# A change to a kernel

A Trainium2 kernel in raw Bass. Each change is traced through the code before it is run; then its result is given, and at the end why.

## The inputs

From the reference program:

~~~python
kernel_name = 'mk_audio_tower_d1_tok_audfeat512_r4_bc9121'
~~~

The reference program's inputs, by name, type and shape:

~~~text
x: float32 [64, 375, 8]
L0_tok_W: float32 [128, 128]
L0_tok_b: float32 [128]
L0_attn_gamma: float32 [128]
L0_attn_beta: float32 [128]
L0_attn_w_qkv: float32 [128, 384]
L0_attn_res_kernel: float32 [8, 1, 33, 1]
L0_attn_w_out: float32 [128, 128]
L0_attn_b_out: float32 [128]
L0_ffn_gate_w: float32 [128, 8]
L0_ffn_gate_b: float32 [8]
L0_ffn_w1: float32 [8, 128, 256]
L0_ffn_b1: float32 [8, 256]
L0_ffn_w2: float32 [8, 256, 128]
L0_ffn_b2: float32 [8, 128]
~~~

## The kernel

This version passes the check below.

~~~python
import concourse.bass as bass
from concourse import mybir
from contextlib import ExitStack
F32 = mybir.dt.float32
U32 = mybir.dt.uint32
ALU = mybir.AluOpType
ACT = mybir.ActivationFunctionType
AX = mybir.AxisListType
RMAX = bass.bass_isa.ReduceOp.max
B, L, C = 64, 375, 8
PATCH, STRIDE = 16, 8
D = PATCH * C
NP = (L - PATCH) // STRIDE + 1
HEADS, DH = 8, 16
M = D // 2
PAD = -NP % M
KER = 33
ITERS = 6
EXPERTS, HID = 8, 256
EPS = 1e-5
NS = NP + 1
HALF = 64
BB = 8
UN = BB // 2
BLOCKS = B // BB
TT = 120
TILES = BB * NP // TT
BT = TILES * TT
BTP = BT + 8
GR = 4
SL = 2 * UN
NY = NS + DH
BW = SL * NS
PADW = float(PAD) ** 0.5
LAM = 3.0625
MU = LAM / 3.5
S_SCALE = 1.0 / (3.5 * LAM)
T_OUT = 0.6875 * LAM / MU
T_IN = 0.84375 / T_OUT
O_PY = 0.84375 / LAM
O_WY = -0.6875 / MU
O_WWY = -0.25 / MU ** 2
CN_ME, CN_MO, CN_ROW, CN_COL, CN_EPS, CN_IOTA, CN_W = 128, 129, 130, 131, 132, 133, 144
def wait(eng, sem, value):
    if isinstance(value, int) and value <= 0:
        return
    eng.wait_ge(sem, value)
def wait_apart(eng, met, *waits):
    waits = [(s, v if isinstance(v, int) else eng.to_reg(v)) for s, v in waits]
    eng.wait_ge(*met)
    for s, v in waits:
        wait(eng, s, v)
class Steps:
    def __init__(self, eng, sem, per, met):
        self.eng, self.sem, self.per, self.met, self.base, self.k = eng, sem, per, met, 0, 0
    def start(self, block):
        self.base, self.k = block * self.per, 0
    def done(self, ins, apart=False):
        ins.then_inc(self.sem, 1)
        self.k += 1
        if apart:
            wait_apart(self.eng, self.met, (self.sem, self.base + self.k))
        else:
            self.eng.wait_ge(self.sem, self.base + self.k)
    def end(self):
        assert self.k == self.per, self.k
def patch_pieces():
    out = []
    for b in range(BB):
        n = 0
        while n < NP:
            t, p = divmod(b * NP + n, TT)
            c = min(NP - n, TT - p)
            out.append((t, p, b, n, c))
            n += c
    return out
def tower(nc, x, tok_w, tok_b, gamma, beta, w_qkv, res_k, w_out, b_out, gate_w, gate_b, w1, b1, w2, b2,
          consts, scratch, out):
    ctx = ExitStack()
    with ctx:
        def sb(name, shape, dt=F32):
            return ctx.enter_context(nc.sbuf_tensor(name, shape, dt))
        def sem(name):
            return ctx.enter_context(nc.semaphore(name))
        bank = [ctx.enter_context(nc.psum_tensor(f"bank{i}", [128, 512], F32)) for i in range(8)]
        cn = sb("cn", [128, CN_W])
        ident = cn[:, 0:128]
        tokw_sb = sb("tokw_sb", [D, D])
        tokb_sb = sb("tokb_sb", [128, D])
        bout_sb = sb("bout_sb", [128, D])
        gam_sb = sb("gam_sb", [D, 1])
        bet_sb = sb("bet_sb", [D, 1])
        wqkv_sb = sb("wqkv_sb", [D, 3 * D])
        wout_sb = sb("wout_sb", [D, D])
        kraw = sb("kraw", [HEADS, KER])
        kpad = sb("kpad", [HEADS, 2 * NP + 1])
        band = sb("band", [128, HEADS, NS])
        bands = sb("bands", [128, HEADS, NS])
        gw_sb = sb("gw_sb", [D, EXPERTS])
        gb_sb = sb("gb_sb", [128, EXPERTS])
        w1_sb = sb("w1_sb", [D, EXPERTS, HID])
        w2_sb = sb("w2_sb", [128, 2 * EXPERTS, D])
        b1_rows = sb("b1_rows", [2 * EXPERTS, 128])
        b1_sb = sb("b1_sb", [128, 2 * EXPERTS])
        b2_sb = sb("b2_sb", [EXPERTS, D])
        resid = sb("resid", [TT, BLOCKS * TILES, D])
        vals = sb("vals", [128, BLOCKS * UN, D])
        gram = sb("gram", [128, BLOCKS * GR * SL, NY])
        colsum = sb("colsum", [128, BLOCKS * GR * SL])
        rowsum = sb("rowsum", [128, BLOCKS * GR * SL])
        pat = sb("pat", [TT, TILES, D])
        patT = sb("patT", [D, BTP])
        h0 = sb("h0", [TT, TILES, D])
        h0b = sb("h0b", [TT, TILES, D])
        x1 = sb("x1", [TT, TILES, D])
        nm = sb("nm", [TT, TILES, D])
        stats = sb("stats", [TT, TILES, 6])
        mv = sb("mv", [TT, TILES, 2])
        sd = sb("sd", [TT, TILES])
        rstd = sb("rstd", [TT, TILES])
        normT = sb("normT", [D, BB, HALF])
        qeo = sb("qeo", [D, BB, 2, NS])
        kT = sb("kT", [D, BB, NS])
        E = [sb(f"E{i}", [128, SL, NS]) for i in range(2)]
        X = [sb(f"X{i}", [128, SL, HALF]) for i in range(2)]
        XT = [sb(f"XT{i}", [128, SL, NY]) for i in range(2)]
        mx = [sb(f"mx{i}", [128, SL]) for i in range(2)]
        r0 = sb("r0", [128, SL])
        cs0 = sb("cs0", [128, SL])
        rs = [sb(f"rs{i}", [128, SL]) for i in range(2)]
        ri = [sb(f"ri{i}", [128, SL]) for i in range(2)]
        rx = [sb(f"rx{i}", [128, SL]) for i in range(2)]
        cmax = sb("cmax", [128, 1])
        den = sb("den", [128, 2])
        den2 = sb("den2", [128, 2])
        dprod = sb("dprod", [128, 1])
        drec = sb("drec", [128, 1])
        lamc = sb("lamc", [128, 1])
        P = [sb(f"P{g}", [128, SL, NY]) for g in range(GR)]
        W = [sb(f"W{g}", [128, SL, NS]) for g in range(GR)]
        T = [sb(f"T{g}", [128, SL, NS]) for g in range(GR)]
        U = [sb(f"U{g}", [128, SL, DH]) for g in range(GR)]
        WY = [sb(f"WY{g}", [128, SL, DH]) for g in range(GR)]
        U2 = [sb(f"U2{g}", [128, SL, DH]) for g in range(GR)]
        vblk = sb("vblk", [128, UN, D])
        O = sb("O", [128, UN, D])
        OT = sb("OT", [D, BTP])
        xn = nm
        stats2, mv2, sd2, rstd2 = stats, mv, sd, rstd
        xnT = sb("xnT", [D, BTP])
        lg = sb("lg", [TT, TILES, EXPERTS])
        top = sb("top", [TT, TILES, 8])
        topi = sb("topi", [TT, TILES, 8], U32)
        topf = sb("topf", [TT, TILES, 8])
        oh1 = sb("oh1", [TT, TILES, EXPERTS])
        oh2 = sb("oh2", [TT, TILES, EXPERTS])
        dl = sb("dl", [TT, TILES, EXPERTS])
        ex = sb("ex", [TT, TILES, EXPERTS])
        em = sb("em", [TT, TILES, EXPERTS])
        es = sb("es", [TT, TILES])
        er = sb("er", [TT, TILES])
        wt = sb("wt", [TT, TILES, EXPERTS])
        wT = sb("wT", [EXPERTS, BTP])
        hT = [[sb(f"hT{i}{f}", [128, BTP]) for f in range(2)] for i in range(2)]
        acc = sb("acc", [TT, TILES, D])
        outb = sb("outb", [TT, TILES, D])
        s_cn, s_wa, s_wb, s_wc = sem("s_cn"), sem("s_wa"), sem("s_wb"), sem("s_wc")
        s_kraw, s_kpad, s_scr, s_band, s_bands = sem("s_kraw"), sem("s_kpad"), sem("s_scr"), sem("s_band"), sem("s_bands")
        s_init, s_psum = sem("s_init"), sem("s_psum")
        s_pat, s_pt, s_patT, s_h, s_h0 = sem("s_pat"), sem("s_pt"), sem("s_patT"), sem("s_h"), sem("s_h0")
        s_mv, s_sd, s_x1, s_res = sem("s_mv"), sem("s_sd"), sem("s_x1"), sem("s_res")
        s_nm, s_nt, s_normT = sem("s_nm"), sem("s_nt"), sem("s_normT")
        s_q, s_k, s_v, s_qk, s_vals, s_vx = sem("s_q"), sem("s_k"), sem("s_v"), sem("s_qk"), sem("s_vals"), sem("s_vx")
        s_s, s_sub, s_ex, s_norm, s_x = sem("s_s"), sem("s_sub"), sem("s_ex"), sem("s_norm"), sem("s_x")
        s_xt, s_xte, s_g, s_gram, s_cs = sem("s_xt"), sem("s_xte"), sem("s_g"), sem("s_gram"), sem("s_cs")
        s_d1, s_d2, s_hb = sem("s_d1"), sem("s_d2"), sem("s_hb")
        s_den, s_den2, s_lamc, s_dd, s_dmax, s_es = (sem("s_den"), sem("s_den2"), sem("s_lamc"), sem("s_dd"),
                                                      sem("s_dmax"), sem("s_es"))
        s_p = [sem(f"s_p{g}") for g in range(GR)]
        s_pp = [sem(f"s_pp{g}") for g in range(GR)]
        s_w = [sem(f"s_w{g}") for g in range(GR)]
        s_t = [sem(f"s_t{g}") for g in range(GR)]
        s_ww = [sem(f"s_ww{g}") for g in range(GR)]
        s_u = [sem(f"s_u{g}") for g in range(GR)]
        s_wy = [sem(f"s_wy{g}") for g in range(GR)]
        s_wye = [sem(f"s_wye{g}") for g in range(GR)]
        s_wwy = [sem(f"s_wwy{g}") for g in range(GR)]
        s_u2 = [sem(f"s_u2{g}") for g in range(GR)]
        s_o = [sem(f"s_o{g}") for g in range(GR)]
        s_vb, s_conv, s_ot, s_OT, s_pr, s_h1 = sem("s_vb"), sem("s_conv"), sem("s_ot"), sem("s_OT"), sem("s_pr"), sem("s_h1")
        s_b1t, s_b1 = sem("s_b1t"), sem("s_b1")
        s_mv2, s_sd2, s_xn, s_xnt, s_xnT = sem("s_mv2"), sem("s_sd2"), sem("s_xn"), sem("s_xnt"), sem("s_xnT")
        s_gt, s_dl, s_exg, s_wt, s_wtt, s_wT, s_b2, s_acc = (sem("s_gt"), sem("s_dl"), sem("s_exg"), sem("s_wt"),
                                                            sem("s_wtt"), sem("s_wT"), sem("s_b2"), sem("s_acc"))
        s_up, s_hT, s_dn, s_mix, s_d3, s_d4, s_out = (sem("s_up"), sem("s_hT"), sem("s_dn"), sem("s_mix"), sem("s_d3"),
                                               sem("s_d4"), sem("s_out"))
        N_WA, N_WB, N_WC = 6, 2, 6
        halves = [(0, NS), (HALF, HALF + NS)]
        pieces = patch_pieces()
        block = ctx.enter_context(nc.Block())
        def over_blocks(eng, body):
            body(0)
            with eng.Fori(1, BLOCKS - 1) as blk:
                body(blk)
            body(BLOCKS - 1)
        def rows3(ap, blk, n):
            return ap[:, bass.ds(blk * n, n), :]
        @block.sync
        def _(sp):
            def load_patches(blk):
                wait(sp, s_pt, blk)
                for t, p, b, n, c in pieces:
                    src = bass.AP(tensor=x.tensor, offset=(blk * BB + b) * (L * C) + n * STRIDE * C,
                                  ap=[[STRIDE * C, c], [1, D]])
                    sp.dma_start(pat[p:p + c, t, :], src).then_inc(s_pat, 16)
            load_patches(0)
            sp.dma_start(kraw[:, :], res_k.rearrange("h a k b -> h (a k b)")).then_inc(s_kraw, 16)
            sp.wait_ge(s_kpad, 2)
            sp.dma_start(scratch[:, :], kpad[:, :]).then_inc(s_scr, 16)
            sp.wait_ge(s_scr, 16)
            for lo, _ in halves:
                src = bass.AP(tensor=scratch.tensor, offset=0, ap=[[1, NS], [2 * NP + 1, HEADS], [1, NS]])
                sp.dma_start(band[lo:lo + NS, :, :], src).then_inc(s_band, 16)
            load_patches(1)
            with sp.Fori(2, BLOCKS) as blk:
                load_patches(blk)
            out_rows = out.rearrange("b n d -> (b n) d")
            def store(blk):
                sp.wait_ge(s_mix, 8 * blk + 8)
                sp.dma_start(out_rows[bass.ds(blk * BT, BT), :].rearrange("(t p) d -> p t d", p=TT),
                             outb[:, :, :]).then_inc(s_out, 16)
            store(0)
            with sp.Fori(1, BLOCKS) as blk:
                store(blk)
            sp.wait_ge(s_out, 16 * BLOCKS)
        @block.gpsimd
        def _(pool):
            pool.dma_start(gw_sb[:, :], gate_w).then_inc(s_wc, 16)
            pool.dma_start(gb_sb[:, :], gate_b.partition_broadcast(128)).then_inc(s_wc, 16)
            pool.dma_start(w1_sb[:, :, :], w1.rearrange("e h f -> h e f")).then_inc(s_wc, 16)
            pool.dma_start(w2_sb[:, :, :], w2.rearrange("e (c f) h -> f (e c) h", c=2)).then_inc(s_wc, 16)
            pool.dma_start(b1_rows[:, :], b1.rearrange("e (c f) -> (e c) f", c=2)).then_inc(s_wc, 16)
            pool.dma_start(b2_sb[:, :], b2).then_inc(s_wc, 16)
            for t in (normT[:, :, :], X[0][:, :, :], X[1][:, :, :], patT[:, BT:BTP], xnT[:, BT:BTP], OT[:, BT:BTP],
                      wT[:, BT:BTP], hT[0][0][:, BT:BTP], hT[0][1][:, BT:BTP], hT[1][0][:, BT:BTP],
                      hT[1][1][:, BT:BTP]):
                pool.memset(t, 0.0).then_inc(s_init, 1)
            def residual(blk):
                pool.wait_ge(s_h0, blk + 1)
                pool.tensor_tensor(out=h0b[:, :, :], in0=h0[:, :, :],
                                   in1=bout_sb[0:TT, :].unsqueeze(1).broadcast_to([TT, TILES, D]),
                                   op=ALU.add).then_inc(s_hb, 1)
                pool.wait_ge(s_hb, blk + 1)
                pool.wait_ge(s_x1, blk + 1)
                pool.tensor_tensor(out=rows3(resid, blk, TILES), in0=h0b[:, :, :], in1=x1[:, :, :],
                                   op=ALU.add).then_inc(s_res, 1)
            def values(blk, g):
                i = blk * GR + g
                pool.wait_ge(s_vals, blk + 1)
                wait(pool, s_g, i - 1)
                src = vals[:, bass.ds(blk * UN, UN), 2 * DH * g:2 * DH * (g + 1)]
                pool.tensor_copy(XT[g % 2][:, :, NS:NY].rearrange("p (u a) d -> p u a d", a=2),
                                 src.rearrange("p u (a d) -> p u a d", a=2)).then_inc(s_vx, 1)
            def scale_rows(blk, g):
                i = blk * GR + g
                pool.wait_ge(s_norm, i + 1)
                wait(pool, s_xt, i - 1)
                pool.tensor_tensor(out=X[g % 2][:, :, 0:NS], in0=E[g % 2][:, :, :],
                                   in1=rx[g % 2][:, :].unsqueeze(2).broadcast_to([128, SL, NS]),
                                   op=ALU.mult).then_inc(s_x, 1)
                pool.tensor_tensor(out=rowsum[:, bass.ds(i * SL, SL)], in0=rs[g % 2][:, :],
                                   in1=ri[g % 2][:, :], op=ALU.mult).then_inc(s_d2, 1)
            pool.wait_ge(s_init, 11)
            pool.wait_ge(s_wa, 16 * N_WA)
            residual(0)
            def body(blk, more=True):
                values(blk, 0)
                scale_rows(blk, 0)
                values(blk, 1)
                scale_rows(blk, 1)
                values(blk, 2)
                if more:
                    residual(blk + 1)
                scale_rows(blk, 2)
                values(blk, 3)
                scale_rows(blk, 3)
            body(0)
            with pool.Fori(1, BLOCKS - 1) as blk:
                body(blk)
            body(BLOCKS - 1, False)
            pool.wait_ge(s_den, 2)
            pool.partition_all_reduce(den2[:, :], den[:, :], 128, RMAX).then_inc(s_den2, 1)
            def block_values(blk):
                wait(pool, s_conv, blk)
                pool.tensor_copy(vblk[:, :, :], rows3(vals, blk, UN)).then_inc(s_vb, 1)
            block_values(0)
            with pool.Fori(1, BLOCKS) as blk:
                block_values(blk)
        @block.scalar
        def _(act):
            act.dma_start(cn[:, :], consts).then_inc(s_cn, 16)
            act.dma_start(tokw_sb[:, :], tok_w).then_inc(s_wa, 16)
            act.dma_start(tokb_sb[:, :], tok_b.partition_broadcast(128)).then_inc(s_wa, 16)
            act.dma_start(bout_sb[:, :], b_out.partition_broadcast(128)).then_inc(s_wa, 16)
            act.dma_start(gam_sb[:, :], gamma.unsqueeze(1)).then_inc(s_wa, 16)
            act.dma_start(bet_sb[:, :], beta.unsqueeze(1)).then_inc(s_wa, 16)
            act.dma_start(wqkv_sb[:, :], w_qkv).then_inc(s_wa, 16)
            act.dma_start(wout_sb[:, :], w_out).then_inc(s_wb, 16)
            def patches(blk):
                act.wait_ge(s_pt, blk + 1)
                wait(act, s_h, blk)
                act.activation(patT[:, 0:BT], bank[0][:, 0:BT], ACT.Copy).then_inc(s_patT, 1)
            def root(blk, j):
                act.wait_ge(s_mv, 2 * blk + j + 1)
                act.activation(sd[:, :], mv[:, :, 1], ACT.Sqrt, bias=cn[0:TT, CN_EPS:CN_EPS + 1]).then_inc(s_sd, 1)
            def normed(blk):
                act.wait_ge(s_nt, blk + 1)
                wait(act, s_v, blk)
                act.activation(normT[:, :, 1:NS], bank[0][:, 0:BT].rearrange("p (b n) -> p b n", b=BB),
                               ACT.Identity, bias=bet_sb[:, 0:1], scale=gam_sb[:, 0:1]).then_inc(s_normT, 1)
            def qkv(blk):
                q = bank[2][:, 0:BW].rearrange("p (b n) -> p b n", b=BB)
                act.wait_ge(s_q, blk + 1)
                act.activation(qeo[:, :, 0, :], q, ACT.Copy, scale=cn[:, CN_ME:CN_ME + 1]).then_inc(s_qk, 1)
                act.activation(qeo[:, :, 1, :], q, ACT.Copy, scale=cn[:, CN_MO:CN_MO + 1]).then_inc(s_qk, 1)
                act.wait_ge(s_k, blk + 1)
                act.activation(kT[:, :, :], bank[3][:, 0:BW].rearrange("p (b n) -> p b n", b=BB),
                               ACT.Copy).then_inc(s_qk, 1)
                act.wait_ge(s_v, blk + 1)
                act.activation(rows3(vals, blk, UN), bank[0][:, :].rearrange("p (u d) -> p u d", u=UN),
                               ACT.Copy).then_inc(s_vals, 1)
            def exps(blk, g):
                act.wait_ge(s_sub, blk * GR + g + 1)
                act.activation(E[g % 2][:, :, :], E[g % 2][:, :, :], ACT.Exp).then_inc(s_ex, 1)
            def xt_out(blk, g):
                i = blk * GR + g
                act.wait_ge(s_xt, i + 1)
                wait(act, s_cs, i - 1)
                wait(act, s_g, i - 1)
                act.activation(XT[g % 2][:, :, 0:NS],
                               bank[6][:, :].rearrange("p (s n) -> p s n", s=SL)[:, :, 0:NS],
                               ACT.Copy).then_inc(s_xte, 1)
            def gram_out(blk, g):
                i = blk * GR + g
                act.wait_ge(s_g, i + 1)
                act.activation(rows3(gram, i, SL), bank[7][:, 0:SL * NY].rearrange("p (s n) -> p s n", s=SL),
                               ACT.Copy).then_inc(s_gram, 1)
            act.wait_ge(s_cn, 16)
            act.wait_ge(s_wa, 16 * N_WA)
            act.wait_ge(s_init, 11)
            patches(0)
            root(0, 0)
            root(0, 1)
            normed(0)
            def body(blk, more=True):
                qkv(blk)
                exps(blk, 0)
                if more:
                    patches(blk + 1)
                exps(blk, 1)
                xt_out(blk, 0)
                if more:
                    root(blk + 1, 0)
                gram_out(blk, 0)
                xt_out(blk, 1)
                exps(blk, 2)
                gram_out(blk, 1)
                if more:
                    root(blk + 1, 1)
                exps(blk, 3)
                xt_out(blk, 2)
                gram_out(blk, 2)
                xt_out(blk, 3)
                if more:
                    normed(blk + 1)
                gram_out(blk, 3)
            body(0)
            with act.Fori(1, BLOCKS - 1) as blk:
                body(blk)
            body(BLOCKS - 1, False)
            act.wait_ge(s_b1t, 1)
            act.activation(b1_sb[:, :], bank[1][:, 0:2 * EXPERTS], ACT.Copy).then_inc(s_b1, 1)
            act.wait_ge(s_lamc, 1)
            def first_p(blk):
                for g in range(GR):
                    i = blk * GR + g
                    wait(act, s_wy[g], blk)
                    src = rows3(gram, i, SL)
                    act.activation(P[g][:, :, 0:NS], src[:, :, 0:NS], ACT.Copy, scale=lamc[:, 0:1]).then_inc(s_p[g], 1)
                    act.activation(P[g][:, :, NS:NY], src[:, :, NS:NY], ACT.Copy).then_inc(s_p[g], 1)
            def attention_rows(blk):
                act.wait_ge(s_ot, blk + 1)
                act.activation(OT[:, 0:BT].rearrange("p (b n) -> p b n", b=BB),
                               bank[4][:, :].rearrange("p (b n) -> p b n", b=BB)[:, :, 1:NS],
                               ACT.Copy).then_inc(s_OT, 1)
            def b_body(blk, before=True):
                first_p(blk)
                if before:
                    attention_rows(blk - 1)
                for g in range(GR):
                    act.wait_ge(s_wy[g], blk + 1)
                    act.activation(WY[g][:, :, :], bank[g][:, 0:SL * DH].rearrange("p (s d) -> p s d", s=SL),
                                   ACT.Copy).then_inc(s_wye[g], 1)
            b_body(0, False)
            with act.Fori(1, BLOCKS) as blk:
                b_body(blk)
            attention_rows(BLOCKS - 1)
            def root2(blk):
                act.wait_ge(s_mv2, blk + 1)
                act.activation(sd2[:, :], mv2[:, :, 1], ACT.Sqrt, bias=cn[0:TT, CN_EPS:CN_EPS + 1]).then_inc(s_sd2, 1)
            def xn_out(blk):
                act.wait_ge(s_xnt, blk + 1)
                act.activation(xnT[:, 0:BT], bank[0][:, 0:BT], ACT.Copy).then_inc(s_xnT, 1)
            def relus(blk, e):
                for f in range(2):
                    j = blk * 16 + 2 * e + f
                    act.wait_ge(s_up, j + 1)
                    wait(act, s_dn, blk * 8 + e - 1)
                    act.activation(hT[e % 2][f][:, 0:BT], bank[4 + f][:, 0:BT], ACT.Relu,
                                   bias=b1_sb[:, 2 * e + f:2 * e + f + 1]).then_inc(s_hT, 1)
            root2(0)
            xn_out(0)
            def c_body(blk, more=True):
                relus(blk, 0)
                act.wait_ge(s_dl, blk + 1)
                act.activation(ex[:, :, :], dl[:, :, :], ACT.Exp).then_inc(s_exg, 1)
                relus(blk, 1)
                act.wait_ge(s_wtt, blk + 1)
                act.activation(wT[:, 0:BT], bank[2][0:EXPERTS, 0:BT], ACT.Copy).then_inc(s_wT, 1)
                for e in range(2, 6):
                    relus(blk, e)
                if more:
                    root2(blk + 1)
                relus(blk, 6)
                relus(blk, 7)
                if more:
                    xn_out(blk + 1)
            c_body(0)
            with act.Fori(1, BLOCKS - 1) as blk:
                c_body(blk)
            c_body(BLOCKS - 1, False)
        @block.vector
        def _(dve):
            for bk in bank:
                dve.memset(bk[:, :], 0.0).then_inc(s_psum, 1)
            dve.memset(kpad[:, :], 0.0).then_inc(s_kpad, 1)
            dve.wait_ge(s_kraw, 16)
            dve.wait_ge(s_kpad, 1)
            first = NP - KER // 2
            dve.tensor_copy(kpad[:, first:first + KER], kraw[:, :]).then_inc(s_kpad, 1)
            a1 = Steps(dve, s_d1, 4, (s_cn, 16))
            a2 = Steps(dve, s_dd, 4 * 6, (s_cn, 16))
            dve.wait_ge(s_cn, 16)
            dve.wait_ge(s_wa, 16 * N_WA)
            def ln_stats(src, st, m, chain):
                for t in range(TILES):
                    ins = dve.bn_stats(st[:, t, :], src(t))
                chain.done(ins, True)
                for t in range(TILES):
                    ins = dve.bn_aggr(m[:, t, :], st[:, t, :])
                return ins
            def ln_apply(dst, src, m, r):
                for t in range(TILES):
                    ins = dve.tensor_scalar(dst[:, t, :], src(t), m[:, t, 0:1], r[:, t:t + 1],
                                            ALU.subtract, ALU.mult)
                return ins
            def embed(blk):
                a1.start(blk)
                dve.wait_ge(s_h, blk + 1)
                wait(dve, s_res, blk)
                dve.tensor_tensor(out=h0[:, :, :],
                                  in0=bank[1][0:TT, 0:TILES * D].rearrange("p (t d) -> p t d", t=TILES),
                                  in1=tokb_sb[0:TT, :].unsqueeze(1).broadcast_to([TT, TILES, D]),
                                  op=ALU.add).then_inc(s_h0, 1)
                dve.wait_ge(s_h0, blk + 1)
                ln_stats(lambda t: h0[:, t, :], stats, mv, a1).then_inc(s_mv, 1)
            def first_norm(blk):
                dve.wait_ge(s_sd, 2 * blk + 1)
                a1.done(dve.reciprocal(rstd[:, :], sd[:, :]))
                ln_apply(x1, lambda t: h0[:, t, :], mv, rstd).then_inc(s_x1, 1)
                dve.wait_ge(s_x1, blk + 1)
                ln_stats(lambda t: x1[:, t, :], stats, mv, a1).then_inc(s_mv, 1)
            def second_norm(blk):
                dve.wait_ge(s_sd, 2 * blk + 2)
                a1.done(dve.reciprocal(rstd[:, :], sd[:, :]))
                wait(dve, s_nt, blk)
                ln_apply(nm, lambda t: x1[:, t, :], mv, rstd).then_inc(s_nm, 1)
            def subtract(blk, g):
                i = blk * GR + g
                S = bank[4 + g % 2][:, 0:BW].rearrange("p (s n) -> p s n", s=SL)
                dve.wait_ge(s_s, i + 1)
                a2.done(dve.reduce_max(mx[g % 2][:, :], S, AX.X))
                wait(dve, s_x, i - 1)
                dve.tensor_tensor(out=E[g % 2][:, :, :], in0=S,
                                  in1=mx[g % 2][:, :].unsqueeze(2).broadcast_to([128, SL, NS]),
                                  op=ALU.subtract).then_inc(s_sub, 1)
            def normalise(blk, g):
                i = blk * GR + g
                e, b = E[g % 2], g % 2
                dve.wait_ge(s_ex, i + 1)
                wait(dve, s_d2, i - 1)
                a2.done(dve.reduce_sum(r0[:, :], e[:, :, :], AX.X))
                a2.done(dve.scalar_tensor_tensor(out=rs[b][:, :], in0=e[:, :, 0], scalar=float(PAD - 1),
                                                 in1=r0[:, :], op0=ALU.mult, op1=ALU.add))
                a2.done(dve.reciprocal(ri[b][:, :], rs[b][:, :]))
                a2.done(dve.tensor_scalar(rx[b][:, :], ri[b][:, :], cn[:, CN_ROW:CN_ROW + 1], None, ALU.mult))
                dve.tensor_scalar(e[:, :, 0], e[:, :, 0], PADW, None, ALU.mult).then_inc(s_norm, 1)
            def columns(blk, g):
                i = blk * GR + g
                dve.wait_ge(s_xte, i + 1)
                a2.done(dve.reduce_sum(cs0[:, :], XT[g % 2][:, :, 0:NS], AX.X))
                dve.scalar_tensor_tensor(out=colsum[:, bass.ds(i * SL, SL)], in0=XT[g % 2][:, :, 0],
                                         scalar=PADW - 1.0, in1=cs0[:, :], op0=ALU.mult,
                                         op1=ALU.add).then_inc(s_cs, 1)
                dve.wait_ge(s_cs, i + 1)
            def body(blk, more=True):
                a2.start(blk)
                subtract(blk, 0)
                subtract(blk, 1)
                normalise(blk, 0)
                if more:
                    embed(blk + 1)
                normalise(blk, 1)
                columns(blk, 0)
                subtract(blk, 2)
                if more:
                    first_norm(blk + 1)
                columns(blk, 1)
                normalise(blk, 2)
                subtract(blk, 3)
                if more:
                    second_norm(blk + 1)
                    a1.end()
                normalise(blk, 3)
                columns(blk, 2)
                columns(blk, 3)
                a2.end()
            embed(0)
            first_norm(0)
            second_norm(0)
            a1.end()
            body(0)
            with dve.Fori(1, BLOCKS - 1) as blk:
                body(blk)
            body(BLOCKS - 1, False)
            dve.reduce_max(cmax[:, :], colsum[:, :], AX.X).then_inc(s_dmax, 1)
            dve.wait_ge(s_d2, BLOCKS * GR)
            dve.reduce_max(den[:, 1:2], rowsum[:, :], AX.X).then_inc(s_den, 1)
            dve.wait_ge(s_dmax, 1)
            dve.tensor_scalar(den[:, 0:1], cmax[:, :], cn[:, CN_COL:CN_COL + 1], None, ALU.mult).then_inc(s_den, 1)
            dve.wait_ge(s_den2, 1)
            dve.tensor_tensor(out=dprod[:, :], in0=den2[:, 0:1], in1=den2[:, 1:2], op=ALU.mult).then_inc(s_dmax, 1)
            dve.wait_ge(s_dmax, 2)
            dve.reciprocal(drec[:, :], dprod[:, :]).then_inc(s_dmax, 1)
            dve.wait_ge(s_dmax, 3)
            dve.tensor_scalar(lamc[:, :], drec[:, :], LAM, None, ALU.mult).then_inc(s_lamc, 1)
            dve.wait_ge(s_band, 16 * 2)
            for lo, hi in halves:
                dve.tensor_scalar(bands[lo:hi, :, :], band[lo:hi, :, ::-1], 1.0 / O_WWY, None, ALU.mult).then_inc(s_bands, 1)
            def psum3(k, n):
                return bank[k][:, 0:SL * n].rearrange("p (s n) -> p s n", s=SL)
            def step(blk, k):
                c = blk * ITERS + k
                for g in range(GR):
                    dve.wait_ge(s_pp[g], c + 1)
                    dve.scalar_tensor_tensor(out=W[g][:, :, :], in0=psum3(g, NS), scalar=S_SCALE,
                                             in1=P[g][:, :, 0:NS], op0=ALU.mult, op1=ALU.subtract).then_inc(s_w[g], 1)
                    dve.wait_ge(s_w[g], c + 1)
                    dve.scalar_tensor_tensor(out=T[g][:, :, :], in0=P[g][:, :, 0:NS], scalar=T_IN, in1=W[g][:, :, :],
                                             op0=ALU.mult, op1=ALU.subtract).then_inc(s_t[g], 1)
                for g in range(GR):
                    dve.wait_ge(s_ww[g], blk * (ITERS - 1) + k + 1)
                    dve.wait_ge(s_t[g], blk * (ITERS - 1) + k + 1)
                    dve.scalar_tensor_tensor(out=P[g][:, :, 0:NS], in0=T[g][:, :, :], scalar=T_OUT, in1=psum3(g, NS),
                                             op0=ALU.mult, op1=ALU.subtract).then_inc(s_p[g], 1)
            def last_step(blk):
                for g in range(GR):
                    dve.wait_ge(s_pp[g], ITERS * blk + ITERS)
                    dve.scalar_tensor_tensor(out=W[g][:, :, :], in0=psum3(g, NY)[:, :, 0:NS], scalar=S_SCALE,
                                             in1=P[g][:, :, 0:NS], op0=ALU.mult, op1=ALU.subtract).then_inc(s_w[g], 1)
                    dve.tensor_scalar(U[g][:, :, :], psum3(g, NY)[:, :, NS:NY], O_PY, None, ALU.mult).then_inc(s_u[g], 1)
            def h1(blk):
                dve.wait_ge(s_pr, blk + 1)
                r = rows3(resid, blk, TILES)
                dve.tensor_tensor(out=r, in0=bank[5][0:TT, 0:TILES * D].rearrange("p (t d) -> p t d", t=TILES),
                                  in1=r, op=ALU.add).then_inc(s_h1, 1)
            def attention_out(blk):
                for g in range(GR):
                    dve.wait_ge(s_wye[g], blk + 1)
                    dve.wait_ge(s_u[g], blk + 1)
                    dve.scalar_tensor_tensor(out=U2[g][:, :, :], in0=WY[g][:, :, :], scalar=O_WY, in1=U[g][:, :, :],
                                             op0=ALU.mult, op1=ALU.add).then_inc(s_u2[g], 1)
                    dve.wait_ge(s_wwy[g], blk + 1)
                    dve.wait_ge(s_u2[g], blk + 1)
                    dve.scalar_tensor_tensor(
                        out=O[:, :, 2 * DH * g:2 * DH * (g + 1)],
                        in0=bank[4 + g][:, 0:SL * DH].rearrange("p (u c) -> p u c", u=UN), scalar=O_WWY,
                        in1=U2[g][:, :, :].rearrange("p (u a) d -> p u (a d)", a=2),
                        op0=ALU.mult, op1=ALU.add).then_inc(s_o[g], 1)
            def b_body(blk, before=True):
                with dve.Fori(0, ITERS - 1) as k:
                    step(blk, k)
                last_step(blk)
                if before:
                    h1(blk - 1)
                attention_out(blk)
            b_body(0, False)
            with dve.Fori(1, BLOCKS) as blk:
                b_body(blk)
            h1(BLOCKS - 1)
            dve.wait_ge(s_h1, BLOCKS)
            c1 = Steps(dve, s_d3, 2, (s_cn, 16))
            c2 = Steps(dve, s_d4, 8, (s_cn, 16))
            def third_norm(blk):
                c1.start(blk)
                r = rows3(resid, blk, TILES)
                ln_stats(lambda t: r[:, t, :], stats2, mv2, c1).then_inc(s_mv2, 1)
                dve.wait_ge(s_sd2, blk + 1)
                c1.done(dve.reciprocal(rstd2[:, :], sd2[:, :]))
                wait(dve, s_xnt, blk)
                ln_apply(xn, lambda t: r[:, t, :], mv2, rstd2).then_inc(s_xn, 1)
                c1.end()
            def every(ap, n):
                return ap.unsqueeze(2).broadcast_to([TT, TILES, n])
            def gate(blk):
                c2.start(blk)
                dve.wait_ge(s_gt, blk + 1)
                wait(dve, s_mix, 8 * blk)
                c2.done(dve.tensor_tensor(
                    out=lg[:, :, :], in0=bank[1][0:TT, 0:TILES * EXPERTS].rearrange("p (t e) -> p t e", t=TILES),
                    in1=gb_sb[0:TT, :].unsqueeze(1).broadcast_to([TT, TILES, EXPERTS]), op=ALU.add), True)
                for t in range(TILES):
                    ins = dve.max(top[:, t, :], lg[:, t, :])
                c2.done(ins)
                dve.tensor_tensor(out=dl[:, :, :], in0=lg[:, :, :], in1=every(top[:, :, 0], EXPERTS),
                                  op=ALU.subtract).then_inc(s_dl, 1)
                for t in range(TILES):
                    ins = dve.max_index(topi[:, t, :], top[:, t, :], lg[:, t, :])
                c2.done(ins)
                c2.done(dve.tensor_copy(topf[:, :, :], topi[:, :, :]))
                places = cn[0:TT, CN_IOTA:CN_IOTA + EXPERTS].unsqueeze(1).broadcast_to([TT, TILES, EXPERTS])
                dve.tensor_tensor(out=oh1[:, :, :], in0=places, in1=every(topf[:, :, 0], EXPERTS), op=ALU.is_equal)
                c2.done(dve.tensor_tensor(out=oh2[:, :, :], in0=places, in1=every(topf[:, :, 1], EXPERTS),
                                          op=ALU.is_equal))
                c2.done(dve.tensor_tensor(out=oh1[:, :, :], in0=oh1[:, :, :], in1=oh2[:, :, :], op=ALU.add))
                dve.wait_ge(s_exg, blk + 1)
                c2.done(dve.tensor_tensor(out=em[:, :, :], in0=ex[:, :, :], in1=oh1[:, :, :], op=ALU.mult))
                dve.reduce_sum(es[:, :], em[:, :, :], AX.X).then_inc(s_es, 1)
                dve.wait_ge(s_es, blk + 1)
                c2.done(dve.reciprocal(er[:, :], es[:, :]))
                dve.tensor_tensor(out=wt[:, :, :], in0=em[:, :, :], in1=every(er[:, :], EXPERTS),
                                  op=ALU.mult).then_inc(s_wt, 1)
                c2.end()
            def start_sum(blk):
                dve.wait_ge(s_b2, blk + 1)
                dve.tensor_tensor(out=acc[:, :, :],
                                  in0=bank[3][0:TT, 0:TILES * D].rearrange("p (t d) -> p t d", t=TILES),
                                  in1=rows3(resid, blk, TILES), op=ALU.add).then_inc(s_acc, 1)
            def mix(blk, e):
                j = blk * EXPERTS + e
                dve.wait_ge(s_dn, j + 1)
                if e == 0:
                    dve.wait_ge(s_acc, blk + 1)
                    dve.wait_ge(s_wt, blk + 1)
                else:
                    dve.wait_ge(s_mix, j)
                dst = acc
                if e == EXPERTS - 1:
                    dst = outb
                    wait(dve, s_out, 16 * blk)
                y = bank[6 + e % 2][0:TT, 0:TILES * D].rearrange("p (t d) -> p t d", t=TILES)
                for t in range(TILES):
                    ins = dve.scalar_tensor_tensor(out=dst[:, t, :], in0=y[:, t, :], scalar=wt[:, t, e:e + 1],
                                                   in1=acc[:, t, :], op0=ALU.mult, op1=ALU.add)
                ins.then_inc(s_mix, 1)
            third_norm(0)
            def c_body(blk, more=True):
                gate(blk)
                start_sum(blk)
                for e in range(6):
                    mix(blk, e)
                if more:
                    third_norm(blk + 1)
                mix(blk, 6)
                mix(blk, 7)
            c_body(0)
            with dve.Fori(1, BLOCKS - 1) as blk:
                c_body(blk)
            c_body(BLOCKS - 1, False)
        @block.tensor
        def _(pe):
            def mm(out, lhsT, rhs, start=True, stop=True):
                return pe.matmul(out, lhsT, rhs, start=start, stop=stop, skip_group_check=True)
            met = (s_cn, 16)
            pe.wait_ge(s_psum, 8)
            pe.wait_ge(s_init, 11)
            pe.wait_ge(s_cn, 16)
            def patches(blk):
                pe.wait_ge(s_pat, 16 * len(pieces) * blk + 16 * len(pieces))
                wait(pe, s_vals, blk)
                for t in range(TILES):
                    ins = pe.transpose(bank[0][:, t * TT:(t + 1) * TT], pat[:, t, :], ident[0:TT, 0:TT])
                ins.then_inc(s_pt, 1)
            def embed(blk):
                pe.wait_ge(s_patT, blk + 1)
                wait(pe, s_h0, blk)
                for t in range(TILES):
                    ins = mm(bank[1][:, t * D:(t + 1) * D], patT[:, t * TT:t * TT + 128], tokw_sb[:, :])
                ins.then_inc(s_h, 1)
            def normed(blk):
                pe.wait_ge(s_nm, blk + 1)
                for t in range(TILES):
                    ins = pe.transpose(bank[0][:, t * TT:(t + 1) * TT], nm[:, t, :], ident[0:TT, 0:TT])
                ins.then_inc(s_nt, 1)
            def qkv(blk):
                pe.wait_ge(s_normT, blk + 1)
                rhs = normT[:, :, 0:NS]
                mm(bank[2][:, 0:BW].rearrange("p (b n) -> p b n", b=BB), wqkv_sb[:, 0:D], rhs).then_inc(s_q, 1)
                mm(bank[3][:, 0:BW].rearrange("p (b n) -> p b n", b=BB), wqkv_sb[:, D:2 * D], rhs).then_inc(s_k, 1)
                for u in range(UN):
                    ins = mm(bank[0][:, u * D:(u + 1) * D], normT[:, 2 * u:2 * u + 2, :].rearrange("p b n -> p (b n)"),
                             wqkv_sb[:, 2 * D:3 * D])
                ins.then_inc(s_v, 1)
            def scores(blk, g):
                i = blk * GR + g
                if g == 0:
                    pe.wait_ge(s_qk, 3 * blk + 3)
                wait(pe, s_sub, i - 1)
                r = slice(32 * g, 32 * g + 32)
                for b in range(BB):
                    for a, (lo, hi) in enumerate(halves):
                        ins = pe.matmul(bank[4 + g % 2][lo:hi, b * NS:(b + 1) * NS], qeo[r, b, a, :], kT[r, b, :],
                                        start=True, stop=True, skip_group_check=True, tile_position=(32 * g, lo))
                ins.then_inc(s_s, 1)
            def turn(blk, g):
                i = blk * GR + g
                pe.wait_ge(s_x, i + 1)
                wait(pe, s_xte, i)
                for u in range(UN):
                    ins = pe.transpose(bank[6][:, u * 128:(u + 1) * 128],
                                       X[g % 2][:, 2 * u:2 * u + 2, :].rearrange("p b n -> p (b n)"), ident)
                ins.then_inc(s_xt, 1)
            def products(blk, g):
                i = blk * GR + g
                wait_apart(pe, met, (s_xte, i + 1), (s_vx, i + 1), (s_gram, i))
                for s in range(SL):
                    for lo, hi in halves:
                        ins = mm(bank[7][lo:hi, s * NY:(s + 1) * NY], XT[g % 2][lo:hi, s, 0:NS], XT[g % 2][lo:hi, s, :])
                ins.then_inc(s_g, 1)
            pe.wait_ge(s_wa, 16 * N_WA)
            patches(0)
            embed(0)
            normed(0)
            def body(blk, more=True):
                qkv(blk)
                scores(blk, 0)
                if more:
                    patches(blk + 1)
                scores(blk, 1)
                if more:
                    embed(blk + 1)
                turn(blk, 0)
                products(blk, 0)
                scores(blk, 2)
                turn(blk, 1)
                products(blk, 1)
                scores(blk, 3)
                turn(blk, 2)
                products(blk, 2)
                if more:
                    normed(blk + 1)
                turn(blk, 3)
                products(blk, 3)
            body(0)
            with pe.Fori(1, BLOCKS - 1) as blk:
                body(blk)
            body(BLOCKS - 1, False)
            pe.wait_ge(s_wc, 16 * N_WC)
            pe.wait_ge(s_wb, 16)
            pe.transpose(bank[1][:, 0:2 * EXPERTS], b1_rows[:, :], ident[0:16, 0:16]).then_inc(s_b1t, 1)
            def squares(g, t, width, n=NS):
                for s in range(SL):
                    for lo, hi in halves:
                        ins = mm(bank[g][lo:hi, s * width:(s + 1) * width], t[lo:hi, s, 0:NS], t[lo:hi, s, 0:width])
                return ins
            def step(blk, k):
                c = blk * ITERS + k
                for g in range(GR):
                    wait_apart(pe, met, (s_p[g], blk * (ITERS + 1) + k + 2))
                    squares(g, P[g], NS).then_inc(s_pp[g], 1)
                for g in range(GR):
                    wait_apart(pe, met, (s_w[g], c + 1))
                    squares(g, W[g], NS).then_inc(s_ww[g], 1)
            def turn_out(blk):
                for g in range(GR):
                    pe.wait_ge(s_o[g], blk + 1)
                for u in range(UN):
                    ins = pe.transpose(bank[4][:, u * 128:(u + 1) * 128], O[:, u, :], ident)
                ins.then_inc(s_ot, 1)
            def project(blk):
                pe.wait_ge(s_OT, blk + 1)
                for t in range(TILES):
                    ins = mm(bank[5][:, t * D:(t + 1) * D], OT[:, t * TT:t * TT + 128], wout_sb[:, :])
                ins.then_inc(s_pr, 1)
            def last_step(blk):
                for g in range(GR):
                    wait_apart(pe, met, (s_vb, blk + 1), (s_h1, blk), (s_o[g], blk))
                    for lo, hi in halves:
                        for a in range(2):
                            h = 2 * g + a
                            dst = bank[4 + g][lo:hi, 0:SL * DH].rearrange("p (u a d) -> p u a d", u=UN, a=2)
                            ins = mm(dst[:, :, a, :], bands[lo:hi, h, :], vblk[lo:hi, :, h * DH:(h + 1) * DH],
                                     start=(a == 0), stop=False)
                ins.then_inc(s_conv, 1)
                for g in range(GR):
                    wait_apart(pe, met, (s_w[g], ITERS * blk + ITERS), (s_u[g], blk + 1))
                    for s in range(SL):
                        for lo, hi in halves:
                            ins = mm(bank[g][lo:hi, s * DH:(s + 1) * DH], W[g][lo:hi, s, :], P[g][lo:hi, s, NS:NY])
                    ins.then_inc(s_wy[g], 1)
                for g in range(GR):
                    wait_apart(pe, met, (s_wye[g], blk + 1))
                    for s in range(SL):
                        for lo, hi in halves:
                            ins = mm(bank[4 + g][lo:hi, s * DH:(s + 1) * DH], W[g][lo:hi, s, :], WY[g][lo:hi, s, :],
                                     start=False, stop=True)
                    ins.then_inc(s_wwy[g], 1)
            def b_body(blk, before=True):
                with pe.Fori(0, ITERS - 1) as k:
                    step(blk, k)
                if before:
                    turn_out(blk - 1)
                for g in range(GR):
                    wait_apart(pe, met, (s_p[g], (ITERS + 1) * blk + ITERS + 1))
                    squares(g, P[g], NY).then_inc(s_pp[g], 1)
                if before:
                    project(blk - 1)
                last_step(blk)
            pe.wait_ge(s_bands, 2)
            b_body(0, False)
            with pe.Fori(1, BLOCKS) as blk:
                b_body(blk)
            turn_out(BLOCKS - 1)
            project(BLOCKS - 1)
            def third_norm(blk):
                pe.wait_ge(s_xn, blk + 1)
                for t in range(TILES):
                    ins = pe.transpose(bank[0][:, t * TT:(t + 1) * TT], xn[:, t, :], ident[0:TT, 0:TT])
                ins.then_inc(s_xnt, 1)
            def gate(blk):
                pe.wait_ge(s_xnT, blk + 1)
                for t in range(TILES):
                    ins = mm(bank[1][:, t * EXPERTS:(t + 1) * EXPERTS], xnT[:, t * TT:t * TT + 128], gw_sb[:, :])
                ins.then_inc(s_gt, 1)
            def up(blk, e):
                for f in range(2):
                    wait(pe, s_hT, blk * 16 + 2 * e + f - 1)
                    mm(bank[4 + f][:, 0:BT], w1_sb[:, e, f * 128:(f + 1) * 128], xnT[:, 0:BT]).then_inc(s_up, 1)
            def weights(blk):
                pe.wait_ge(s_wt, blk + 1)
                for t in range(TILES):
                    ins = pe.transpose(bank[2][0:EXPERTS, t * TT:(t + 1) * TT], wt[:, t, :], ident[0:TT, 0:TT])
                ins.then_inc(s_wtt, 1)
            def second_bias(blk):
                pe.wait_ge(s_wT, blk + 1)
                wait(pe, s_acc, blk)
                for t in range(TILES):
                    ins = mm(bank[3][:, t * D:(t + 1) * D], wT[:, t * TT:t * TT + 128], b2_sb[:, :])
                ins.then_inc(s_b2, 1)
            def down(blk, e):
                j = blk * EXPERTS + e
                pe.wait_ge(s_hT, 2 * j + 2)
                wait(pe, s_mix, j - 1)
                for t in range(TILES):
                    for f in range(2):
                        ins = mm(bank[6 + e % 2][:, t * D:(t + 1) * D], hT[e % 2][f][:, t * TT:t * TT + 128],
                                 w2_sb[:, 2 * e + f, :], start=(f == 0), stop=(f == 1))
                ins.then_inc(s_dn, 1)
            third_norm(0)
            gate(0)
            def c_body(blk, more=True):
                up(blk, 0)
                up(blk, 1)
                weights(blk)
                down(blk, 0)
                second_bias(blk)
                for e in range(2, EXPERTS):
                    up(blk, e)
                    down(blk, e - 1)
                if more:
                    third_norm(blk + 1)
                down(blk, EXPERTS - 1)
                if more:
                    gate(blk + 1)
            c_body(0)
            with pe.Fori(1, BLOCKS - 1) as blk:
                c_body(blk)
            c_body(BLOCKS - 1, False)
_INS = ['x', 'L0_tok_W', 'L0_tok_b', 'L0_attn_gamma', 'L0_attn_beta', 'L0_attn_w_qkv', 'L0_attn_res_kernel',
        'L0_attn_w_out', 'L0_attn_b_out', 'L0_ffn_gate_w', 'L0_ffn_gate_b', 'L0_ffn_w1', 'L0_ffn_b1',
        'L0_ffn_w2', 'L0_ffn_b2']
def shape_constants():
    import numpy as np
    cn = np.zeros((128, CN_W), np.float32)
    cn[:, 0:128] = np.eye(128)
    p = np.arange(128)
    cn[:, CN_ME] = np.where(p // DH % 2 == 0, DH ** -0.5, 0.0)
    cn[:, CN_MO] = np.where(p // DH % 2 == 1, DH ** -0.5, 0.0)
    cn[:, CN_ROW] = np.where(p % HALF == 0, PADW, 1.0)
    cn[:, CN_COL] = np.where(p % HALF == 0, 1.0 / PADW, np.where(p % HALF < NS, 1.0, 0.0))
    cn[:, CN_EPS] = EPS
    cn[:, CN_IOTA:CN_IOTA + EXPERTS] = np.arange(EXPERTS)
    return cn
def kernel(**inputs):
    import numpy as _np
    import concourse.bacc as _bacc
    from concourse.bass_utils import run_bass_kernel_spmd as _run
    nc = _bacc.Bacc("TRN2", target_bir_lowering=False, num_devices=1)
    arrays, args = {}, []
    for name in _INS:
        a = _np.ascontiguousarray(inputs[name])
        arrays[f"in_{name}"] = a
        args.append(nc.dram_tensor(f"in_{name}", a.shape, F32, kind="ExternalInput").ap())
    arrays["in_consts"] = shape_constants()
    consts = nc.dram_tensor("in_consts", (128, CN_W), F32, kind="ExternalInput").ap()
    scratch = nc.dram_tensor("scratch", (HEADS, 2 * NP + 1), F32, kind="Internal").ap()
    out = nc.dram_tensor("out", (B, NP, D), F32, kind="ExternalOutput").ap()
    tower(nc, *args, consts, scratch, out)
    r = _run(nc, [arrays], core_ids=[0])
    return r.results[0]["out"]
~~~

## The check

Each version is built for the chip and then run in the instruction-level simulator with its race detector on. The run must end, and the outputs must be finite and agree with the reference within bounds. A version can fail by a data race, a semaphore race, a deadlock, NaN or inf, wrong values, a read of memory that it has not written, or a refusal by the build. The simulator fills memory that was never written with NaN and refuses most reads of bytes that still belong to an earlier tile.

## Change 1, to the kernel above

~~~diff
--- before.py
+++ after.py
@@ -40,6 +40,7 @@
 O_PY = 0.84375 / LAM
 O_WY = -0.6875 / MU
 O_WWY = -0.25 / MU ** 2
+WARM = 5
 CN_ME, CN_MO, CN_ROW, CN_COL, CN_EPS, CN_IOTA, CN_W = 128, 129, 130, 131, 132, 133, 144
 def wait(eng, sem, value):
     if isinstance(value, int) and value <= 0:
@@ -379,7 +380,7 @@
                 body(blk)
             body(BLOCKS - 1, False)
             act.wait_ge(s_b1t, 1)
-            act.activation(b1_sb[:, :], bank[1][:, 0:2 * EXPERTS], ACT.Copy).then_inc(s_b1, 1)
+            act.activation(b1_sb[:, :], bank[6][:, 0:2 * EXPERTS], ACT.Copy).then_inc(s_b1, 1)
             act.wait_ge(s_lamc, 1)
             def first_p(blk):
                 for g in range(GR):
@@ -543,6 +544,9 @@
             with dve.Fori(1, BLOCKS - 1) as blk:
                 body(blk)
             body(BLOCKS - 1, False)
+            dve.wait_ge(s_gram, BLOCKS * GR)
+            for g in range(GR):
+                dve.memset(bank[g][:, :], 0.0).then_inc(s_psum, 1)
             dve.reduce_max(cmax[:, :], colsum[:, :], AX.X).then_inc(s_dmax, 1)
             dve.wait_ge(s_d2, BLOCKS * GR)
             dve.reduce_max(den[:, 1:2], rowsum[:, :], AX.X).then_inc(s_den, 1)
@@ -745,7 +749,8 @@
                 wait_apart(pe, met, (s_xte, i + 1), (s_vx, i + 1), (s_gram, i))
                 for s in range(SL):
                     for lo, hi in halves:
-                        ins = mm(bank[7][lo:hi, s * NY:(s + 1) * NY], XT[g % 2][lo:hi, s, 0:NS], XT[g % 2][lo:hi, s, :])
+                        ins = mm(bank[7][lo:hi, s * NY:(s + 1) * NY], XT[g % 2][lo:lo + HALF, s, 0:NS],
+                                 XT[g % 2][lo:lo + HALF, s, :])
                 ins.then_inc(s_g, 1)
             pe.wait_ge(s_wa, 16 * N_WA)
             patches(0)
@@ -777,11 +782,14 @@
             body(BLOCKS - 1, False)
             pe.wait_ge(s_wc, 16 * N_WC)
             pe.wait_ge(s_wb, 16)
-            pe.transpose(bank[1][:, 0:2 * EXPERTS], b1_rows[:, :], ident[0:16, 0:16]).then_inc(s_b1t, 1)
+            pe.transpose(bank[6][:, 0:2 * EXPERTS], b1_rows[:, :], ident[0:16, 0:16]).then_inc(s_b1t, 1)
+            for _ in range(WARM):
+                mm(bank[5][:, :], ident, w1_sb[:, 0:2, :].rearrange("p e f -> p (e f)"))
             def squares(g, t, width, n=NS):
                 for s in range(SL):
                     for lo, hi in halves:
-                        ins = mm(bank[g][lo:hi, s * width:(s + 1) * width], t[lo:hi, s, 0:NS], t[lo:hi, s, 0:width])
+                        ins = mm(bank[g][lo:hi, s * width:(s + 1) * width], t[lo:lo + HALF, s, 0:NS],
+                                 t[lo:lo + HALF, s, 0:width])
                 return ins
             def step(blk, k):
                 c = blk * ITERS + k
@@ -816,13 +824,15 @@
                     wait_apart(pe, met, (s_w[g], ITERS * blk + ITERS), (s_u[g], blk + 1))
                     for s in range(SL):
                         for lo, hi in halves:
-                            ins = mm(bank[g][lo:hi, s * DH:(s + 1) * DH], W[g][lo:hi, s, :], P[g][lo:hi, s, NS:NY])
+                            ins = mm(bank[g][lo:hi, s * DH:(s + 1) * DH], W[g][lo:lo + HALF, s, :],
+                                     P[g][lo:lo + HALF, s, NS:NY])
                     ins.then_inc(s_wy[g], 1)
                 for g in range(GR):
                     wait_apart(pe, met, (s_wye[g], blk + 1))
                     for s in range(SL):
                         for lo, hi in halves:
-                            ins = mm(bank[4 + g][lo:hi, s * DH:(s + 1) * DH], W[g][lo:hi, s, :], WY[g][lo:hi, s, :],
+                            ins = mm(bank[4 + g][lo:hi, s * DH:(s + 1) * DH], W[g][lo:lo + HALF, s, :],
+                                     WY[g][lo:lo + HALF, s, :],
                                      start=False, stop=True)
                     ins.then_inc(s_wwy[g], 1)
             def b_body(blk, before=True):
@@ -837,6 +847,7 @@
                     project(blk - 1)
                 last_step(blk)
             pe.wait_ge(s_bands, 2)
+            pe.wait_ge(s_psum, 8 + GR)
             b_body(0, False)
             with pe.Fori(1, BLOCKS) as blk:
                 b_body(blk)
~~~

### Trace

1. Hunks in order.
 - Constant `WARM = 5`.
 - ACT copies b1 out of `bank[6]` instead of `bank[1]`.
 - DVE waits `s_gram >= BLOCKS * GR`, then memsets banks 0 to 3 with four increments on `s_psum`.
 - `products` reads `XT` rows `lo:lo + HALF` instead of `lo:hi`.
 - The b1 transpose writes `bank[6]`, followed by five matmuls into the whole of `bank[5]` from `ident` and `w1_sb[:, 0:2, :]`.
 - `squares` and two matmuls of `last_step` read 64 rows of `P`, `W` and `WY`.
 - PE waits `s_psum >= 8 + GR` before phase B.

2. Sizes. NP = 359 // 8 + 1 = 45, NS = 46, PAD = 19, BLOCKS = 8, GR = 4, SL = 8, NY = 62, BT = 360, BW = 368. `halves` is (0, 46) and (64, 110). The new contractions add rows 46..63 and 110..127. Both operands need finite values there, and each product has to be zero. K = 64 starting at partition 0 or 64 fits the 32-row strips, and both operands span the same rows. Output rows and M = 46 are unchanged, so the pair (0, 0) and (64, 64) still writes disjoint quadrants of a bank.

3. Who writes the spare rows of `XT[:, :, 0:NS]`? `turn` transposes `X[:, 2u:2u+2, :]`, so `bank[6]` partition 64b + n holds column n of X slot 2u + b. Pool memsets all of `X[0]` and `X[1]`, and `scale_rows` writes only `X[...][:, :, 0:NS]`. Columns 46..63 stay 0.0, so rows 46..63 and 110..127 of `bank[6]` are zero. `xt_out` copies all 128 partitions. PE waited `s_init` 11 before any of this. Could a NaN in another partition of X leak through the transpose? Partitions 46..63 of E come from `bank[4]` and `bank[5]` rows set to zero by the first memset: max 0, exp(0) = 1, sum 46 + 18 = 64, all finite. No leak.

4. Spare rows of `XT[:, :, NS:NY]`: Pool copies from `vals`, 128 partitions, and `vals` comes from matmuls whose stationary is the full 128 columns of `normT[:, 2u:2u+2, :]`. `normT` is memset and written only in `1:NS`, so columns 46..63 are zero and those `vals` rows are 0. The additional Gram products are 0 * 0. The same instructions that write the old rows write these, so the waits `(s_xte, i + 1), (s_vx, i + 1)` cover them. The next overwrite of `XT` already waits on `s_g`.

5. Spare rows of `gram`. `bank[7]` is written in phase A only by `products`, in `lo:hi`. The initial memset leaves rows 46..63 and 110..127 at zero, and `gram_out` copies all partitions. For i = 0, 15 and 31 these rows stay 0. `first_p` multiplies by finite `lamc` or copies, so the spare rows of P are zero in all 62 columns.

6. Spare rows of `W`, `T`, `P` during iteration. `W = psum3 * S_SCALE - P` reads all 128 partitions of `bank[g]`. Phase A left banks 0 to 3 with full-height results: transposes and v in bank 0, the embedding in bank 1, q in bank 2, k in bank 3. Would that residue enter the contraction? The four new memsets clear all 512 columns. After that, phase B writes banks 0 to 3 only through `squares(g, ...)` and the WY matmul, both into `lo:hi`. The b1 transpose, which would have filled 128 rows of bank 1, now goes to bank 6. So k = 0: W = 0, T = 0, P = 0; k = 4 the same; `last_step`: W = 0, U = 0. `WY` copies `bank[g][:, 0:128]`, whose spare rows are 0. Block 7 begins with the same zero rows, since `project` uses bank 5 and `turn_out` bank 4. Each extra product is zero.

7. Are the memsets ordered after phase A's accesses to banks 0..3? DVE waits `s_gram >= 32`, given by `gram_out(7, 3)`.
 - Bank 0: ACT's read increments `s_vals`; Pool `values` waits for it and gives `s_vx`; PE `products` waits for that and gives `s_g`; ACT then gives `s_gram`. PE's write was met by ACT at `s_v`.
 - Banks 2 and 3: ACT's reads give `s_qk`; PE waits 24 before `scores(7, 0)`, and `s_s` reaches DVE.
 - Bank 1: the last read is DVE's own addition in `embed(7)`, with `dve.wait_ge(s_h0, blk + 1)` after it; the last PE write was met by `s_h`.
 All accesses close before the memset.

8. Are the memsets ordered before phase B? `pe.wait_ge(s_psum, 8 + GR)` needs 12, and DVE gives exactly 8 + 4, so all of them are needed. The first `squares` comes later on PE, and DVE's first read of `bank[g]` waits `s_pp[g] >= 1`, which follows PE's wait. The DVE read after write thus has a semaphore path, as the Trainium skill's Vector page demands instead of trusting the DRAIN.

9. Could the early `pe.wait_ge(s_psum, 8)` be met by other increments? The ninth increment follows `s_gram` 32, which depends on PE work issued after that wait. Only the first eight can meet it. `s_gram` totals 32, with ACT as its sole incrementer, so DVE's wait needs each one.

10. Deadlock on DVE's new wait? `gram_out(7, 3)` needs `products(7, 3)`, then `s_xte` 32, `s_vx` 32 and `s_gram` 31. `xt_out(7, 3)` needs `s_cs >= 30`, already issued by DVE in `columns`. `s_x` 32 needs `s_norm` 32, also given inside `body`. Nothing required sits behind the new wait on DVE. `s_den` and `s_lamc` are only delayed.

11. b1 in bank 6. Last earlier use: `turn(7, 3)` writes and `xt_out(7, 3)` reads, giving `s_xte` 32. PE waits for that in `products(7, 3)` before the b1 transpose. ACT reads after `s_b1t`. The next writer of bank 6 is the conv matmul g = 2 in `last_step(0)`. `s_b1` is waited by nobody, so is the write after this read ordered? ACT performs the b1 copy before `first_p(0)`, and PE has waited `s_p[g] >= 2` and more for every g. The Trainium skill's PSUM page calls the ScalarE queue strict FIFO, and the P increments fire on completion of later ACT instructions. ACT's b1 read therefore precedes. The other engines use banks 0..5 in that interval, so bank 6 is not shared.

12. Warm matmuls. `ident` is [128, 128] and `w1_sb[:, 0:2, :]` flattens to 2 * 256 = 512 fp32, contiguous, one 2 KiB bank, at the limit. `w1_sb` was loaded under `s_wc`, waited at 16 * 6; `cn` under `s_cn`, waited at 16. Previous use of bank 5: `scores(7, 3)`, read by DVE in `subtract(7, 3)`. PE then waited `s_x` 32 in `turn(7, 3)`, reached through `s_norm` 32, which follows both DVE reads. The order holds.

13. What do the warm values do later? Bank 5 is rewritten by the conv with `start=(a == 0)`, which clears the bits of the whole bank in the written quadrants; a = 1 then overwrites its own columns, and WWY adds with `start=False`. Bits are sound. Matmuls complete in program order per the Trainium skill's TensorE page, so `s_wwy[1]` covers the warm writes although they carry no increment. Spare rows of bank 5 keep w1 values in block 0 and hold results of `project` after it, and bank 6 keeps b1 values in columns 0..15; all are finite. `attention_out` places them in O partitions 46..63 and 110..127, which become bank 4 columns 46..63 of a slot. `attention_rows` reads only `1:NS`. They do not reach the output, and O is not contracted except with the identity.

14. Weighing. No fault was found. The riskiest access is the 64-row read of `W[g]` and `P[g]`, which relies on zero spare rows in banks 0..3. It closes by `dve.memset(bank[g][:, :], 0.0)` together with `pe.wait_ge(s_psum, 8 + GR)` and the move of b1 to bank 6. The second risk is the unwaited `s_b1`, closed by ACT's FIFO order before `s_p`. The forecast is a pass.

Verdict before the run: it passes the check (chance of passing: 91 in 100).

### Result

The version passed the check.

## Why change 1 passed

A near version failed with a data race:

~~~text
PsumBankConflict: PSUM bank conflict (core 0): Activation READ(bank7) and the earlier PE WRITE(bank7) both use PSUM bank 7, partitions 0-31, and nothing orders them: the earlier instruction is PE instruction #1273 and engine Activation is only synchronized with PE instructions through #1272.
Prior Instruction I-2573 :  PE Matmult wait:S[s_wb]>=16 out=[dt.float32@bank7_set:[[512, 128], [1, 16]]] in=[dt.float32@cn_set:[[144, 16], [1, 16]], dt.float32@b1_rows_set:[[128, 16], [1, 128]]] start_tensor_calc=True stop_tensor_calc=True is_transpose=True tile_size=(32, 128) tile_position=(0, 0)  update:S[s_b1t]++1
[cut]
~~~

From that version to this one:

~~~diff
--- before.py
+++ after.py
@@ -381,5 +381,5 @@
             body(BLOCKS - 1, False)
             act.wait_ge(s_b1t, 1)
-            act.activation(b1_sb[:, :], bank[7][:, 0:2 * EXPERTS], ACT.Copy).then_inc(s_b1, 1)
+            act.activation(b1_sb[:, :], bank[6][:, 0:2 * EXPERTS], ACT.Copy).then_inc(s_b1, 1)
             act.wait_ge(s_lamc, 1)
             def first_p(blk):
@@ -783,7 +783,7 @@
             pe.wait_ge(s_wc, 16 * N_WC)
             pe.wait_ge(s_wb, 16)
-            pe.transpose(bank[7][:, 0:2 * EXPERTS], b1_rows[:, :], ident[0:16, 0:16]).then_inc(s_b1t, 1)
+            pe.transpose(bank[6][:, 0:2 * EXPERTS], b1_rows[:, :], ident[0:16, 0:16]).then_inc(s_b1t, 1)
             for _ in range(WARM):
-                mm(bank[6][:, :], ident, w1_sb[:, 0:2, :].rearrange("p e f -> p (e f)"))
+                mm(bank[5][:, :], ident, w1_sb[:, 0:2, :].rearrange("p e f -> p (e f)"))
             def squares(g, t, width, n=NS):
                 for s in range(SL):
~~~

The b1 transpose is the weak place. It follows `products(7, 3)` on PE and waits only on `s_wc` and `s_wb`, so its bank must already have been evacuated.

In the near version it wrote `bank[7]`. There `products(7, 3)`, i = 31, had waited `(s_gram, i)`, that is 31. The 32nd increment comes from `gram_out(7, 3)`, which reads `bank[7]` after `s_g` 32, and PE did not wait for it. The message names the PE write by its `S[s_b1t]++1` and says Activation is synchronised only through #1272. The reader's own line is cut from the message, but the code leaves only `gram_out(7, 3)`: the b1 copy waits for `s_b1t`, which #1273 raises, and PE had waited for the 31 earlier reads of bank 7 through `s_gram`.

In this version the bank is 6. Its last reader is `xt_out(7, 3)`, whose `s_xte` reaches 32, and `wait_apart(pe, met, (s_xte, i + 1), (s_vx, i + 1), (s_gram, i))` makes PE wait for exactly that before the transpose.

Moving `WARM` to `bank[5]` keeps the unwaited matmuls off the bank that ACT reads for b1. DVE's last reads of bank 5 precede `s_norm` 32, hence `s_x` 32, which `turn(7, 3)` waits for.

The deciding rule is in the Trainium skill's PSUM page and in the message: two engines on one bank and quadrant must be ordered. The chip was not run.

The trace in hindsight. The forecast was right. Step 11 decided it: `s_xte` 32 is waited by PE in `products(7, 3)` before the transpose into bank 6, and the next writer of that bank follows the ACT copy through `s_p`. Step 12 closed bank 5 for the warm matmuls, and steps 6 to 8 closed the zero spare rows.

Recounted: 4 * 8 = 32 Gram groups, 8 + 4 = 12 for `s_psum`, 3 * 7 + 3 = 24 for `s_qk`, 46 + 18 = 64.

The pass settles, for the simulator, the unwaited `s_b1` and the warm writes without an increment. It does not settle how the chip treats them.

To carry over. When scratch work on PE is moved to another PSUM bank at a phase boundary, find that bank's last reader and check that PE has already waited for that reader's final increment or for one that follows it, as `s_x` 32 does for bank 5 here; a wait that trails by one, such as `(s_gram, i)`, does not by itself cover the last read.
